# A change to a kernel

A Trainium2 kernel in raw Bass. Each change is traced through the code before it is run; then its result is given, and at the end why.

## The inputs

The reference program's inputs, by name, type and shape:

~~~text
L0_attn_x: float32 [4, 256, 256]
L0_attn_W_in: float32 [1024, 256]
L0_attn_conv_w: float32 [512, 4]
L0_attn_conv_b: float32 [512]
L0_attn_W_x: float32 [160, 512]
L0_attn_W_dt: float32 [512, 128]
L0_attn_b_dt: float32 [512]
L0_attn_A_log: float32 [512, 16]
L0_attn_Dp: float32 [512]
L0_attn_W_out: float32 [256, 512]
L0_ffn_positions: int32 [2, 128]
L0_ffn_ln1_w: float32 [256]
L0_ffn_ln2_w: float32 [256]
L0_ffn_q_w: float32 [3072, 256]
L0_ffn_kv_w: float32 [4160, 256]
L0_ffn_o_w: float32 [256, 2048]
L0_ffn_gate_w: float32 [16, 256]
L0_ffn_w1: float32 [16, 352, 256]
L0_ffn_w2: float32 [16, 256, 176]
L0_ffn_sh_gu_w: float32 [704, 256]
L0_ffn_sh_down_w: float32 [256, 352]
~~~

## The kernel

This version passes the check below. Parts that the changes do not touch are left out, as marked.

~~~python
from contextlib import ExitStack
import numpy as np
import concourse.bass as bass
from concourse import mybir
F32 = mybir.dt.float32
F32R = mybir.dt.float32r
BF16 = mybir.dt.bfloat16
ALU = mybir.AluOpType
ACT = mybir.ActivationFunctionType
AX = mybir.AxisListType
P = 128
BATCH, SEQ, D = 4, 256, 256
T = BATCH * SEQ
TT = T // P
DC = D // P
HALF = T // 2
E_IN = 512
EC = E_IN // P
NS = 16
NTAP = 4
# ... lines 21 to 24 left out
GH = 4
NG = NH // GH
PACK = 1024
NE, EI, TOPK, NSH = 16, 176, 4, 2
SHI = NSH * EI
SH_TILES = (SHI + P - 1) // P
NM_R = NE * EI // P
NM = SH_TILES + NM_R
GM = 5
# ... lines 34 to 37 left out
def banks(ps, first, n=1):
    return ps[:, first:first + n, :].rearrange("p b n -> p (b n)")
PHASES = 4
RING = 8
# ... lines 42 to 48 stand in the diff
PACK_AFTER = (42, 44, 46, 50)
STATS_BEHIND, VARIANCES_AFTER, ROOTS_AFTER, NEWTON_AFTER = 7, 52, 54, 55
SCALE_AFTER = (58, 58, 60, 60)
class Space:
    def __init__(self, nc, keep):
        with ExitStack() as ctx:
            def sb(name, shape, dt=F32):
                return ctx.enter_context(nc.sbuf_tensor(f"m_{name}", shape, dt))
# ... lines 57 to 63 stand in the diff
        with ExitStack() as ctx:
            def parts(name, shape):
                return [ctx.enter_context(nc.sbuf_tensor(f"a_{name}{part}", shape, F32R)) for part in "hl"]
            def sb(name, shape):
                return ctx.enter_context(nc.sbuf_tensor(f"a_{name}", shape, F32))
# ... lines 69 to 79 left out
            def sb(name, shape, dt=F32):
                return ctx.enter_context(nc.sbuf_tensor(f"e_{name}", shape, dt))
# ... lines 82 to 85 left out
            self.wT = sb("wT", [NE, T])
# ... lines 87 to 93 left out
            self.wb = sb("wb", [P, GM, T])
        self.rest = keep["rest"]
        self.fifth = keep["raw"][:, GM - 1, :]
class Rows:
    BANK = ((0, 4), (5, 0))
    def __init__(self, nc, ctx, keep, ps, space):
        def sem(n):
            return ctx.enter_context(nc.semaphore(f"rows_{n}"))
        self.nc, self.keep, self.ps = nc, keep, ps
        self.hi, self.lo = space.rows
# ... lines 104 to 113 left out
    def high(self, act, half, c):
        act.wait_ge(self.turned, 2 * half + c + 1)
        self.nc.scalar.activation(self.hi[:, c, half * HALF:(half + 1) * HALF], self.ps[:, self.BANK[half][c], :],
                                  ACT.Copy, scale=self.keep["ln1"][:, c:c + 1]).then_inc(self.hi_done, 1)
    def low(self, dve, half, c):
        toks = slice(half * HALF, (half + 1) * HALF)
        dve.wait_ge(self.hi_done, 2 * half + c + 1)
        self.nc.vector.scalar_tensor_tensor(out=self.lo[:, c, toks], in0=self.ps[:, self.BANK[half][c], :],
                                            scalar=self.keep["ln1"][:, c:c + 1], in1=self.hi[:, c, toks].bitcast(F32),
                                            op0=ALU.mult, op1=ALU.subtract).then_inc(self.lo_done, 1)
def mamba_block(nc, ctx, d, keep, ps, space, rows):
    def sb(name, shape, dt=F32):
        return ctx.enter_context(nc.sbuf_tensor(name, shape, dt))
    def sem(name):
        return ctx.enter_context(nc.semaphore(name))
# ... lines 129 to 132 left out
    w_x = wl[:, 0:EC * 2 * P].rearrange("p (c n) -> p c n", c=EC)
    dt = wl[:, EC * 2 * P:EC * 2 * P + T]
    w_dt = wl[:, EC * 2 * P + T:EC * 2 * P + T + E_IN]
    w_out = space.fifth.rearrange("p (c n) -> p c n", c=EC)
    chan = sb("m_chan", [P, EC, CH])
# ... lines 138 to 147 stand in the diff
    def decay_of(n):
        if n % 2 == 0:
            return banks(ps, DA_BANK, 2)
# ... lines 151 to 160 left out
    def prod_of(n, i):
        k = n // 2 % 2
        if n < PROD_MOVES:
            at = (2 + k) * UNIT + i * 2 * P
# ... lines 165 to 176 stand in the diff
    dt_ready, dt_sb_ready = sem("m_dt_ready"), sem("m_dt_sb_ready")
    bc_ready, bc_part, bc_rest = sem("m_bc_ready"), sem("m_bc_part"), sem("m_bc_rest")
# ... lines 179 to 202 left out
    x_kept, wh_done, w_done = keep["x_kept"], keep["wh_done"], keep["w_done"]
# ... lines 204 to 206 left out
    def phase(n):
        return n // NS
# ... lines 209 to 214 left out
    def halves(ph):
        half = ph // 2
        return slice(half * HALF, (half + 1) * HALF)
    def pair_of(ph):
        return 2 * (ph % 2)
    def slot(n):
# ... lines 221 to 232 left out
    def sync(sp):
# ... lines 234 to 246 left out
        def load_b(n):
            k = n // 2
            if k >= B_BUFS:
                sp.wait_ge(dbx_ready, k - B_BUFS + 1)
            sp.dma_start(b_sb[:, k % B_BUFS, :], bc_dram[n % NS:n % NS + 1, halves(phase(n))].to_broadcast([P, HALF])
                         ).then_inc(ld_b[k % B_BUFS], 16)
        def load_c(n):
            k = pool_below(n)
            if k >= C_BUFS:
                sp.wait_ge(hcp_ready, k - C_BUFS + 1)
            row = NS + n % NS
            sp.dma_start(c_sb[:, k % C_BUFS, :], bc_dram[row:row + 1, halves(phase(n))].to_broadcast([P, HALF])
                         ).then_inc(ld_c[k % C_BUFS], 16)
# ... lines 260 to 271 left out
    def gpsimd(pool):
# ... lines 273 to 275 left out
        pool.wait_ge(keep["made"], 3)
# ... lines 277 to 292 stand in the diff
        pool.wait_ge(att_zero, 2)
        nc.gpsimd.affine_select(out=identb[:], in_=identb[:], compare_op=ALU.not_equal, fill=1.0, base=0,
                                pattern=[[-1, P]], channel_multiplier=1).then_inc(att_shaped, 1)
# ... lines 296 to 300 left out
        def unit_in(n):
            ph, k = phase(n), n // 2
            pool.wait_ge(ld_b[k % B_BUFS], 16 * (k // B_BUFS + 1))
# ... lines 304 to 307 left out
            nc.gpsimd.tensor_tensor(
                split(slot(n)), du[:, pair_of(ph):pair_of(ph) + 2, halves(ph)],
                b_sb[:, k % B_BUFS:k % B_BUFS + 1, :].to_broadcast([P, 2, HALF]), ALU.mult).then_inc(dbx_ready, 1)
        def times_c(n):
            k = pool_below(n)
            pool.wait_ge(ld_c[k % C_BUFS], 16 * (k // C_BUFS + 1))
# ... lines 314 to 324 left out
        for j in range(GH):
            if j == 1:
                times_c(UNITS - 2)
            pool.wait_ge(wh_done, j + 1)
            if j >= 2:
                pool.wait_ge(scan_done, UNITS - 6 + 2 * j)
            nc.gpsimd.tensor_tensor(space.w[1][:, j, :], keep["raw"][:, j, :], space.w[0][:, j, :].bitcast(F32),
                                    ALU.subtract).then_inc(w_done, 1)
        for half in range(2):
            pool.wait_ge(turned, 2 * half + 2)
            pool.wait_ge(newton, 4 * half + 4)
            for i in range(half * TT // 2, (half + 1) * TT // 2):
                nc.gpsimd.tensor_scalar(x1[:, i, :], hid[:, i, :], stats[:, i, 0:1], norm[:, 1, 0, i:i + 1],
                                        ALU.subtract, ALU.mult).then_inc(kept, 1)
        pool.wait_ge(kept, TT)
        nc.gpsimd.tensor_copy(hid[:], x1[:]).then_inc(hid_ready, 1)
    def tensor(pe):
        def pair(r, steps):
            if r >= Z0:
                pe.wait_ge(pair_free, r - 3)
            elif r == DELTA0 + 3:
                pe.wait_ge(bc_rest, 1)
# ... lines 347 to 349 left out
            for th in range(2):
                if r == 0 and th == 1:
                    pe.wait_ge(ld_x1, 16)
                for k, (lhs, rhs) in enumerate(steps):
                    if (r, th, k) == (0, 0, 1):
                        pe.wait_ge(ld_x0b, 16)
                    mm = nc.tensor.matmul(pair_banks(r)[:, th * HALF:(th + 1) * HALF], lhs,
                                          rhs[:, th * HALF:(th + 1) * HALF], start=(k == 0), stop=(k == len(steps) - 1))
            mm.then_inc(pair_ready, 1)
        def project_in(r, c):
            pair(r, [(w_in[:, k, c * P:(c + 1) * P], xT[:, k, :]) for k in range(DC)])
# ... lines 361 to 367 stand in the diff
            for i in range(TT):
                mm = nc.tensor.transpose(ps[:, TURN_BANK, i * NS:(i + 1) * NS], bc_rows[0:NS, i * P:(i + 1) * P],
                                         ident[0:NS, 0:NS])
# ... lines 371 to 382 left out
        def turn_in(n):
            pe.wait_ge(prod_ready, n // 2 + 1)
            if n == 1:
                pe.wait_ge(pair_free, 3 * EC)
            else:
                pe.wait_ge(scan_done, n - 1)
            for c in range(2):
                for i in range(TT // 2):
                    mm = nc.tensor.transpose(ps[:, IN_BANK + c, i * P:(i + 1) * P], prod_of(n, i)[:, c * P:(c + 1) * P],
                                             ident[:])
            mm.then_inc(in_ready, 1)
        def project_x(c):
            pe.wait_ge(xc_ready, c + 1)
            for o in range(2):
# ... lines 397 to 399 left out
                if c == EC - 1:
                    mm.then_inc(dt_ready if o == 0 else bc_ready, 1)
# ... lines 402 to 412 left out
        for c in range(EC):
            pair(DELTA0 + c, [(w_dt[:, c * P:(c + 1) * P], dt)])
        pe.wait_ge(ld_w2, 16)
        for c in range(EC):
# ... lines 417 to 424 stand in the diff
        def start_y(ph):
            if ph == 0:
                pe.wait_ge(dp_ready, EC)
# ... lines 428 to 439 left out
        def out_tile(i):
            k = i // 2
            if i == 0:
                pe.wait_ge(turn_free, 1 + 2 * EC)
# ... lines 444 to 454 left out
        def first_parts(i):
            if i == 4:
# ... lines 457 to 464 stand in the diff
                start_y(phase(n))
            if by_vector(n):
                pe.wait_ge(hc_ready, vector_below(n + 1))
            else:
                pe.wait_ge(hcp_ready, pool_below(n + 1))
            for c in range(2):
                sum_y(n, c)
        for n in range(UNITS + 2):
# ... lines 473 to 475 left out
                broadcast_c(vector_units[vector_units.index(n - 2) + 1])
# ... lines 477 to 482 stand in the diff
                first_parts(5)
            if n == UNITS + 1:
# ... lines 485 to 492 stand in the diff
                if n - 1 - b in OUT_AT:
# ... lines 494 to 496 left out
        for c in range(2, EC):
            pe.wait_ge(y_done, 2 * PHASES - EC + c + 1)
# ... lines 499 to 502 left out
    def scalar(act):
        act.dma_start(xT[:, 1, 0:HALF], d["xT"][:, 1, 0:HALF]).then_inc(ld_x0b, 16)
        act.wait_ge(ld_chan, 16)
        nc.scalar.activation(negA[:], chan[:, :, NTAP + 3:], ACT.Exp).then_inc(a_exp, 1)
        nc.scalar.preload_act_table_set("silu_and_others")
        act.wait_ge(pads_ready, 1)
        def copy_xp(c):
# ... lines 510 to 512 left out
            nc.scalar.activation(conv[:, c, :], banks(ps, 2 * (c % 2), 2), ACT.Identity, bias=conv_b[c],
                                 scale=taps(c, NTAP - 1)).then_inc(pair_free, 1)
        def silu_xc(c):
            act.wait_ge(conv_step, (NTAP - 1) * (c + 1))
# ... lines 517 to 561 left out
        def product(n):
# ... lines 563 to 565 left out
            if n % NS == 1:
                act.wait_ge(turn_free, 1 + EC * (ph // 2) + pair_of(ph) + 2)
            for i in range(TT // 2):
                tile = ph // 2 * (TT // 2) + i
# ... lines 570 to 589 stand in the diff
        exp_v(2)
# ... lines 591 to 620 left out
        def take_out(k):
            act.wait_ge(o_ready, k + 1)
            nc.scalar.activation(hid[:, 2 * k:2 * k + 2, :].rearrange("p i n -> p (i n)"), ps[:, TURN_BANK, :],
                                 ACT.Copy).then_inc(o_free, 1)
# ... lines 625 to 637 left out
        def keep_row(i):
            act.wait_ge(st, i + 1)
            nc.scalar.activation(hid[:, i, :], ps[:, LATE_BANK[i], 0:D], ACT.Copy).then_inc(x_kept, 1)
# ... lines 641 to 662 left out
        rows.high(act, 0, 0)
        rows.high(act, 0, 1)
        for i in range(TT // 2, TT):
            keep_row(i)
        roots(1)
# ... lines 668 to 673 stand in the diff
            for k in range(NTAP - 1):
                if k:
                    dve.wait_ge(conv_step, (NTAP - 1) * c + k)
                nc.vector.scalar_tensor_tensor(out=out, in0=xpad[:, c, :, k:k + SEQ], scalar=taps(c, k), in1=out,
                                               op0=ALU.mult, op1=ALU.add).then_inc(conv_step, 1)
# ... lines 679 to 688 stand in the diff
                dve.wait_ge(t_ready, c - 1)
# ... lines 690 to 693 left out
            nc.vector.scalar_tensor_tensor(out=spt[:, c % 2, :], in0=spu[:, c % 2, :], scalar=-1.0,
                                           in1=spa[:, c % 2, :], op0=ALU.add, op1=ALU.subtract).then_inc(t_ready, 1)
        def relu_rest(c):
            dve.wait_ge(pair_free, DELTA0 + c + 1)
            dve.wait_ge(t_ready, c + 1)
            nc.vector.tensor_tensor(conv[:, c, :], conv[:, c, :], spt[:, c % 2, :], ALU.subtract).then_inc(rt_ready, 1)
        def sum_delta(c):
            dve.wait_ge(l_ready, c + 1)
# ... lines 702 to 716 stand in the diff
        one_plus(2)
# ... lines 718 to 725 left out
        dve.wait_ge(pair_free, 3 * EC)
# ... lines 727 to 735 left out
        def scan(n):
# ... lines 737 to 745 left out
            nc.vector.tensor_tensor_scan(slot(n), decay_of(n), unit_in, 0.0, ALU.mult, ALU.add).then_inc(scan_done, 1)
# ... lines 747 to 819 left out
    for part, (first, stop) in enumerate(parts):
# ... lines 821 to 838 left out
def inverse_root(nc, dve, stats, col, eps, sq, rc, nw, before=0):
# ... lines 840 to 859 left out
def attention_block(nc, ctx, d, keep, ps, space, rows):
    def sb(name, shape, dt=F32):
        return ctx.enter_context(nc.sbuf_tensor(name, shape, dt))
    def sem(name):
        return ctx.enter_context(nc.semaphore(f"a_{name}"))
# ... lines 865 to 869 left out
    wh_done, w_done, hid_ready = keep["wh_done"], keep["w_done"], keep["hid_ready"]
# ... lines 871 to 894 left out
        first = tile0 + 2 * (u - 4)
# ... lines 896 to 941 left out
    def tensor(pe):
# ... lines 943 to 945 left out
        def project_to(bank, u, j_next, pair_next, tile0):
            if u < 4:
                for c in range(DC):
                    at = ((u // 2) * DC + c) * HD
                    toks = slice((u % 2) * HALF, (u % 2 + 1) * HALF)
# ... lines 951 to 977 left out
        def weigh(n, j, b):
            pe.wait_ge(pl_done, n + 1)
            if not (isinstance(n, int) and n < 2):
                pe.wait_ge(ol_done, n - 1)
            bank, cols = ps[:, 6 + b % 2, :], slice((j % 2) * HD, (j % 2 + 1) * HD)
            vs = [[x[:, j // 2, 2 * b + kt, cols] for x in v] for kt in range(2)]
            three_passes(nc, bank[:, 0:SEQ], vs[0], [x[:, b % 2, 0:2 * P] for x in pT], True, False)
            three_passes(nc, bank[:, P:SEQ], vs[1], [x[:, b % 2, 2 * P:3 * P] for x in pT], False,
                         True).then_inc(o_ready, 1)
# ... lines 987 to 995 left out
        def early_output(i):
            if i == 0:
                pe.wait_ge(r_free, out_unit(LAST, 0))
                pe.wait_ge(ol_done, LAST * (GH * BATCH) + (GH - 1) * BATCH)
                pe.wait_ge(w_done, LAST * GH + 2 * GH - 1)
            last_output(i, range(GH - 1))
        def last_pair(i):
            pe.wait_ge(ol_done, LAST * (GH * BATCH) + (GH - 1) * BATCH + i // 2 + 1)
            if i == 0:
                pe.wait_ge(w_done, LAST * GH + 2 * GH)
# ... lines 1006 to 1010 left out
        pe.wait_ge(w_done, 1)
        first(0)
        pe.wait_ge(rows.lo_done, 2)
        first(1)
        pe.wait_ge(w_done, 2)
# ... lines 1016 to 1024 left out
        pe.wait_ge(rows.lo_done, 4)
# ... lines 1026 to 1030 left out
        def step(g, j):
            n = g * (GH * BATCH) + j * BATCH
            units = units_of(g, j)
            def fill(u):
                if u in units:
                    if u == 0:
                        pe.wait_ge(w_done, g * GH + (j + 2))
                    if u == 4:
                        pe.wait_ge(w_done, g * GH + (2 * (j // 2) + 4))
# ... lines 1040 to 1048 stand in the diff
                turn(n + 2, 2)
                early_output(2)
                weigh(n + 1, j, 1)
# ... lines 1052 to 1061 left out
            fill(1)
            scores(n + 3, j, 3)
# ... lines 1064 to 1071 stand in the diff
            fill(4)
            pe.wait_ge(r_free, unit(g, j, 3) + 1)
            scores(n + BATCH, j + 1, 0)
            weigh(n + 3, j, 3)
# ... lines 1076 to 1086 left out
    def high_of_o(act, n, j, b):
        act.wait_ge(o_ready, n + 1)
        nc.scalar.activation(o[0][:, j, b * SEQ:(b + 1) * SEQ], ps[:, 6 + b % 2, 0:SEQ],
                             ACT.Copy).then_inc(oh_done, 1)
    def scalar(act):
        def high_o(n, j, b):
            high_of_o(act, n, j, b)
        def pack(j, loads, cols=slice(0, PACK)):
            act.wait_ge(ld_w[j], loads)
            nc.scalar.activation(w[0][:, j, cols], raw[:, j, cols], ACT.Copy).then_inc(wh_done, 1)
        def high_of(n, u, bank, out):
            act.wait_ge(r_ready, n + 1)
            nc.scalar.activation(out, bank, ACT.Copy, scale=QSCALE if u < 2 else 1.0).then_inc(rh_done, 1)
        def high(n, u, out):
            high_of(n, u, ring(u), out)
# ... lines 1102 to 1125 left out
        def step(g, j):
# ... lines 1127 to 1145 left out
            fill(1)
            high_p(n + 1, 1)
# ... lines 1148 to 1155 stand in the diff
            high_o(n + 2, j, 2)
            fill(4)
            exps(n + BATCH, 0)
            high_o(n + 3, j, 3)
# ... lines 1160 to 1168 left out
    def vector(dve):
# ... lines 1170 to 1179 left out
        def maxes(n, b):
            dve.wait_ge(s_ready, n + 1)
            if not (isinstance(n, int) and n < BATCH):
                dve.wait_ge(pT_ready, n + (1 - BATCH))
# ... lines 1184 to 1200 left out
        def low_o(n, j, b):
            toks = slice(b * SEQ, (b + 1) * SEQ)
            dve.wait_ge(oh_done, n + 1)
            nc.vector.tensor_tensor(o[1][:, j, toks], ps[:, 6 + b % 2, 0:SEQ], o[0][:, j, toks].bitcast(F32),
                                    ALU.subtract).then_inc(ol_done, 1)
# ... lines 1206 to 1225 left out
        def step(g, j):
# ... lines 1227 to 1256 left out
            low_p(n + 1, 1)
            normalize(n + 2, 2)
# ... lines 1259 to 1266 stand in the diff
            fill(4)
            maxes(n + BATCH, 0)
            maxes(n + (BATCH + 1), 1)
            low_o(n + 3, j, 3)
# ... lines 1271 to 1283 left out
    def scores_over(engine):
        engine.wait_ge(s_ready, NH * BATCH)
    return (sync, gpsimd, tensor, scalar, vector), (late_output, last_high, last_sum, summed, scores_over)
def expert_block(nc, ctx, d, keep, ps, space, xn, after, out):
    def sb(name, shape, dt=F32):
        return ctx.enter_context(nc.sbuf_tensor(name, shape, dt))
    def sem(name):
        return ctx.enter_context(nc.semaphore(f"e_{name}"))
# ... lines 1292 to 1296 left out
    w, a, aw, sg, wT, wb, xr = space.e_w, space.e_a, space.aw, space.sg, space.wT, space.wb, space.xr
    lg, ex, gt, eq, cum, wf = space.routing
    top, cnt, tot = space.top, space.cnt, space.tot
    wt_dram = nc.dram_tensor("wt", (NE, T), F32, kind="Internal").ap()
    late_output, last_high, last_sum, summed, scores_over = after
    stats, ln_w = keep["stats"], keep["ln2"]
    sq_done, log_done, root, mean_sq = sem("squares"), sem("log"), sem("root"), sem("mean_sq")
    newton, scaled, turned = sem("rms_newton"), sem("scaled"), sem("turned")
    hi_done, xn_done = sem("hi_done"), sem("xn_done")
    wh_done, w_done = sem("wh_done"), sem("w_done")
    dh_done, d_done = sem("dh_done"), sem("d_done")
    gh_done, gl_done = sem("gh_done"), sem("gl_done")
    lgT_ready, lgT_done, lg_ready = sem("lgT_ready"), sem("lgT_done"), sem("lg_ready")
# ... lines 1310 to 1315 stand in the diff
    dn_ready, dn_free = sem("dn_ready"), sem("dn_free")
# ... lines 1317 to 1323 left out
    def halves(half):
        return slice(half * HALF, (half + 1) * HALF)
    def turn_bank(half, c):
        return ps[:, 2 + 2 * half + c, :]
    FIRST_TILES = ((0, 0), (1, 0), (0, 1), (1, 1))
    DOWN_AT = [[k] for k in range(GM - 2)] + [[GM - 2, GM - 1], []]
    def sync(sp):
        def load(g, j):
            sp.wait_ge(w_done, g * GM + (j + 1 - GM))
            sp.dma_start(raw[:, j, 0:FPACK], d["expert_w"][g * GM + j]).then_inc(ld_w[j], 16)
        def spread(g, k):
            row = (g * GM + k - SH_TILES) * P
            cut = min(EI - row % EI, P)
# ... lines 1337 to 1349 stand in the diff
            spread(0, k)
        for k in range(SH_TILES):
# ... lines 1352 to 1364 left out
    def gpsimd(pool):
        pool.wait_ge(gh_done, 1)
        nc.gpsimd.tensor_tensor(gate[1][:], gate_raw[:], gate[0][:].bitcast(F32), ALU.subtract).then_inc(gl_done, 1)
        def rest(j, k, cols, high, low):
# ... lines 1369 to 1381 stand in the diff
                    rest(g * GM + kd, kd, slice(2 * D, 3 * D), dh_done, d_done)
                rest(g * GM + (k + GM), k, slice(0, 2 * D), wh_done, w_done)
    def tensor(pe):
# ... lines 1385 to 1393 left out
        def logits(half):
# ... lines 1395 to 1397 left out
            for c in range(DC):
                mm = three_passes(nc, ps[0:NE, 6 + half, :], [x[:, c, :] for x in gate],
                                  [x[:, c, halves(half)] for x in xn], c == 0, c == DC - 1)
            mm.then_inc(lgT_ready, 1)
        def turn_logits():
            pe.wait_ge(lgT_done, 2)
# ... lines 1404 to 1415 stand in the diff
                    elif known and n - 2 < N_SH:
                        pe.wait_ge(aw_done, n - 1)
                    else:
                        pe.wait_ge(up_done, n - (1 + N_SH))
                for c in range(DC):
                    at = o * D + c * P
                    mm = three_passes(nc, ps[:, 2 * o + slot, :], [x[:, k, at:at + P] for x in w],
                                      [x[:, c, toks] for x in xn], c == 0, c == DC - 1)
                mm.then_inc(ready, 1)
        def turn_weights():
# ... lines 1426 to 1442 stand in the diff
            turn(1)
# ... lines 1444 to 1451 stand in the diff
            if first:
                first_tiles()
            for k in range(2 if first else 0, GM):
                for th in range(2):
                    gate_up(g, g * (2 * GM) + (2 * k + th), th, k, th)
# ... lines 1457 to 1463 stand in the diff
        turn(0)
# ... lines 1465 to 1469 left out
    def scalar(act):
        act.wait_ge(keep["made"], 3)
        act.wait_ge(keep["ld_small"], 32)
        nc.scalar.activation(gate[0][:], gate_raw[:], ACT.Copy).then_inc(gh_done, 1)
        def high_w(k, loads):
            act.wait_ge(ld_w[k], loads)
            nc.scalar.activation(w[0][:, k, 0:2 * D], raw[:, k, 0:2 * D], ACT.Copy).then_inc(wh_done, 1)
        def high_d(g, k):
            act.wait_ge(ld_w[k], g * 16 + 32)
            if k == 0 and not (isinstance(g, int) and g == 0):
                act.wait_ge(dn_ready, g * TT)
            nc.scalar.activation(w[0][:, k, 2 * D:3 * D], raw[:, k, 2 * D:3 * D], ACT.Copy).then_inc(dh_done, 1)
        def squares(i):
            summed(act, i)
            nc.scalar.activation(xr[:, i, :], hid[:, i, :], ACT.Square, accum_out=stats[:, i, 0:1]).then_inc(sq_done, 1)
# ... lines 1485 to 1491 left out
        def high_x(half, c):
            act.wait_ge(turned, 2 * half + c + 1)
# ... lines 1494 to 1500 stand in the diff
        for i in range(TT // 2):
# ... lines 1502 to 1510 stand in the diff
        nc.scalar.preload_act_table_set("silu_and_others")
        def take_logits(half):
            act.wait_ge(lgT_ready, half + 1)
            nc.scalar.activation(wT[:, halves(half)], ps[0:NE, 6 + half, :], ACT.Copy).then_inc(lgT_done, 1)
        def silu(n, slot):
# ... lines 1516 to 1518 left out
            nc.scalar.activation(sg[:, slot, :], ps[:, slot, :], ACT.Silu).then_inc(sg_done, 1)
        def high(n, slot, k, th):
            act.wait_ge(aw_done, n + 1)
# ... lines 1522 to 1548 stand in the diff
                first_tiles()
            for k in range(2 if first else 0, GM):
                n = g * (2 * GM) + 2 * k
                silu(n, 0)
# ... lines 1553 to 1563 stand in the diff
            group(g)
        for part, tiles in enumerate(LN_PARTS):
# ... lines 1566 to 1573 left out
    def vector(dve):
# ... lines 1575 to 1579 left out
        def mean_squares(half):
            of = stats[:, tiles_of(half), :]
            dve.wait_ge(sq_done, (half + 1) * TT // 2)
            nc.vector.tensor_scalar(of[:, :, 5], of[:, :, 0], 1.0 / D, RMS_EPS, ALU.mult, ALU.add).then_inc(mean_sq, 1)
# ... lines 1584 to 1612 left out
        def chosen():
            chain(nc.vector.tensor_tensor(gt[:], lg[:], fourth, ALU.is_gt))
            chain(nc.vector.tensor_tensor(eq[:], lg[:], fourth, ALU.is_equal))
            chain(nc.vector.tensor_reduce(cnt[:, :, 0], gt[:], AX.X, ALU.add))
            for i in range(TT):
                m = nc.vector.tensor_tensor_scan(cum[:, i, :], eq[:, i, :], eq[:, i, :], cnt[:, i, 0:1],
                                                 ALU.bypass, ALU.add)
            chain(m)
            chain(nc.vector.tensor_scalar(cum[:], cum[:], float(TOPK), None, ALU.is_le))
            chain(nc.vector.tensor_tensor(eq[:], eq[:], cum[:], ALU.mult))
            chain(nc.vector.tensor_tensor(gt[:], gt[:], eq[:], ALU.add))
        def routing_weights():
            dve.wait_ge(ex_done, 2)
            chain(nc.vector.tensor_tensor(ex[:], ex[:], gt[:], ALU.mult))
            chain(nc.vector.tensor_reduce(tot[:, :, 0], ex[:], AX.X, ALU.add))
            chain(nc.vector.reciprocal(tot[:], tot[:]))
            nc.vector.tensor_tensor(wf[:], ex[:], tot[:].to_broadcast([P, TT, NE]), ALU.mult).then_inc(wf_done, 1)
        def products(g, n, slot, k, th):
            dve.wait_ge(u_ready, n + 1)
            dve.wait_ge(sg_done, n + 1)
            if isinstance(n, int) and n < N_SH:
                if n >= 2:
                    dve.wait_ge(ah_done, n - 1)
                    dve.wait_ge(al_done, n - 1)
                nc.vector.tensor_tensor(aw[:, slot, :], sg[:, slot, :], ps[:, 2 + slot, :], ALU.mult
                                        ).then_inc(aw_done, 1)
                return
            nc.vector.tensor_tensor(sg[:, slot, :], sg[:, slot, :], ps[:, 2 + slot, :], ALU.mult).then_inc(up_done, 1)
# ... lines 1641 to 1646 stand in the diff
                                    ).then_inc(aw_done, 1)
        def low(n, slot, k, th):
            toks = slice(th * HALF, (th + 1) * HALF)
            dve.wait_ge(ah_done, n + 1)
            nc.vector.tensor_tensor(a[1][:, k, toks], aw[:, slot, :], a[0][:, k, toks].bitcast(F32),
                                    ALU.subtract).then_inc(al_done, 1)
        def add_down(g, i):
            dve.wait_ge(dn_ready, g * TT + (i + 1))
            nc.vector.tensor_tensor(hid[:, i, :], hid[:, i, :], ps[:, 6 + i % 2, 0:D], ALU.add).then_inc(dn_free, 1)
        def first_tiles():
# ... lines 1657 to 1659 left out
            low(0, 0, *FIRST_TILES[0])
            products(0, 1, 1, *FIRST_TILES[1])
# ... lines 1662 to 1677 stand in the diff
            if first:
                first_tiles()
            for k in range(3 if first else 0, GM):
                n = g * (2 * GM) + 2 * k
# ... lines 1682 to 1713 left out
    def sb(name, shape, dt=F32):
        return ctx.enter_context(nc.sbuf_tensor(name, shape, dt))
# ... lines 1716 to 1729 left out
        "rest": sb("rest", [P, 3 * HALF]),
# ... lines 1731 to 1738 left out
def program(nc, d, out):
    with ExitStack() as ctx:
        ps = ctx.enter_context(nc.psum_tensor("ps", [P, 8, 512], F32))
        keep = constants(nc, ctx)
        with ExitStack() as part:
            space = Space(nc, keep)
            part.enter_context(nc.sbuf_tensor("shared", [P, SHARED], F32))
            rows = Rows(nc, part, keep, ps, space)
# ... lines 1747 to 1775 left out
def layouts(i):
# ... lines 1777 to 1795 left out
    rows = np.zeros((3, NM * P, D), np.float32)
# ... lines 1797 to 1833 left out
~~~

## The check

Each version is built for the chip and then run in the instruction-level simulator with its race detector on. The run must end, and the outputs must be finite and agree with the reference within bounds. A version can fail by a data race, a semaphore race, a deadlock, NaN or inf, wrong values, a read of memory that it has not written, or a refusal by the build. The simulator fills memory that was never written with NaN and refuses most reads of bytes that still belong to an earlier tile.

## Change 1, to the kernel above

~~~diff
--- before.py
+++ after.py
@@ -42,7 +42,7 @@
 UNITS = PHASES * NS
 UNIT = 2 * HALF
 B_BUFS = C_BUFS = 3
-SHARED = (2 * GH * PACK + EC * BATCH * (SEQ + NTAP - 1) + 4 * EC * T + NS * P // 2 + (B_BUFS + C_BUFS) * HALF
+SHARED = (2 * GH * PACK + EC * BATCH * (SEQ + NTAP - 1) + 4 * EC * T + T + (B_BUFS + C_BUFS) * HALF
           + RING * UNIT)
 TURN_AT = (4, 6, 18, 20, 22, 24)
 OUT_AT = (36, 44, 52, 56)
@@ -57,7 +57,7 @@
             self.first = sb("first", [P, 2, GH * PACK])
             self.xpad = sb("xpad", [P, EC, BATCH, SEQ + NTAP - 1])
             self.conv, self.xc, self.delta, self.du = (sb(n, [P, EC, T]) for n in ("conv", "xc", "delta", "du"))
-            self.sel = sb("sel", [P, NS, P], BF16)
+            self.bcp = sb("bcp", [P, T], F32R)
             self.c_sb = sb("c_sb", [P, C_BUFS, HALF])
             self.b_sb = sb("b_sb", [P, B_BUFS, HALF])
             self.ring = sb("ring", [P, RING, UNIT])
@@ -138,10 +138,11 @@
     negA = sb("m_negA", [P, EC, NS])
     xpad, conv, xc, delta, du = space.xpad, space.conv, space.xc, space.delta, space.du
     z = xpad[:].rearrange("p c b t -> p c (b t)")[:, :, 0:T]
-    bcp = space.rest[:, 0:T // 2].bitcast(BF16)
+    bcp = space.bcp
+    pick, sel = sb("m_pick", [P, NS]), sb("m_sel", [P, NS], F32R)
     dp_diag = space.rest[:, T // 2:T // 2 + EC * P].rearrange("p (c n) -> p c n", c=EC)
     b_T = space.rest[:, T // 2 + EC * P:T // 2 + EC * P + TT * NS].rearrange("p (i s) -> p i s", i=TT)
-    sel, b_sb, c_sb = space.sel, space.b_sb, space.c_sb
+    b_sb, c_sb = space.b_sb, space.c_sb
     bc_rows = wl[0:2 * NS, 0:T]
     ring = space.ring
     DA_BANK, IN_BANK, Y_BANK, TURN_BANK, C_BANK = 4, 6, 2, 0, 1
@@ -165,12 +166,11 @@
             return wh[:, at:at + 2 * P]
         return delta[:, 2 * k + i // 2, i % 2 * 2 * P:(i % 2 + 1) * 2 * P]
     spa, spl, spu, spt = (ring[:, 2 * i:2 * i + 2, :] for i in range(4))
-    bcr = du[:, 0, :]
     yT = conv
     ld_chan, ld_x0, ld_x0b, ld_x1, ld_w0, ld_w1, ld_w2, ld_wx, ld_wdt, ld_wo = (
         sem(f"m_ld_{n}") for n in ("chan", "x0", "x0b", "x1", "w0", "w1", "w2", "wx", "wdt", "wo"))
     pads_ready = sem("m_pads_ready")
-    sel_zero, sel_ready = sem("m_sel_zero"), sem("m_sel_ready")
+    sel_zero, pick_ready, sel_ready = sem("m_sel_zero"), sem("m_pick_ready"), sem("m_sel_ready")
     pair_ready, pair_free = sem("m_pair_ready"), sem("m_pair_free")
     conv_step = sem("m_conv_step")
     xc_ready = sem("m_xc_ready")
@@ -277,16 +277,15 @@
         nc.gpsimd.affine_select(out=ident[:], in_=ident[:], compare_op=ALU.not_equal, fill=1.0, base=0,
                                 pattern=[[-1, P]], channel_multiplier=1).then_inc(keep["shaped"], 1)
         nc.gpsimd.memset(xpad[:, :, :, 0:NTAP - 1], 0.0).then_inc(pads_ready, 1)
-        nc.gpsimd.memset(sel[:], 0.0).then_inc(sel_zero, 1)
+        nc.gpsimd.memset(pick[:], 0.0).then_inc(sel_zero, 1)
         pool.wait_ge(sel_zero, 1)
-        for n, q in enumerate((0, 2, 3)):
+        for n, q in enumerate((0, 2)):
             if n:
-                pool.wait_ge(sel_ready, n)
-            v = sel[32 * q:32 * q + 32, :, :]
+                pool.wait_ge(pick_ready, n)
+            v = pick[32 * q:32 * q + 32, :]
             nc.gpsimd.affine_select(out=v, in_=v, compare_op=ALU.not_equal, fill=1.0, base=-NS,
-                                    pattern=[[-1, NS], [0, P]], channel_multiplier=1
-                                    ).then_inc(sel_ready, 1)
-        pool.wait_ge(sel_ready, 3)
+                                    pattern=[[-1, NS]], channel_multiplier=1).then_inc(pick_ready, 1)
+        pool.wait_ge(pick_ready, 2)
         mask, identb = keep["mask"], keep["identb"]
         nc.gpsimd.memset(identb[:], 0.0).then_inc(att_zero, 1)
         nc.gpsimd.memset(mask[:], 0.0).then_inc(att_zero, 1)
@@ -361,7 +360,7 @@
         def broadcast_c(n):
             if n > 1:
                 pe.wait_ge(hc_ready, vector_below(n))
-            nc.tensor.matmul(ps[:, C_BANK, :], sel[:, n % NS, :], bcp[:, halves(phase(n))],
+            nc.tensor.matmul(ps[:, C_BANK, :], sel[:, n % NS:n % NS + 1].to_broadcast([P, P]), bcp[:, halves(phase(n))],
                              start=True, stop=True).then_inc(c_ready, 1)
         def turn_b():
             pe.wait_ge(keep["shaped"], 1)
@@ -417,8 +416,8 @@
             project_in(Z0 + c, EC + c)
         pe.wait_ge(pair_free, Z0 + 1)
         turn_b()
-        pe.wait_ge(bc_part, 3)
-        pe.wait_ge(sel_ready, 3)
+        pe.wait_ge(bc_rest, 1)
+        pe.wait_ge(sel_ready, 1)
         broadcast_c(1)
         for k in range(2):
             turn_du(k)
@@ -457,8 +456,8 @@
                 pe.wait_ge(lo_done, 1)
             nc.tensor.matmul(ps[:, LATE_BANK[i], 0:D], ident[:], hid[:, i, :], start=True, stop=False,
                              skip_group_check=True)
+        turn_in(1)
         start_y(0)
-        turn_in(1)
         vector_units = [n for n in range(UNITS) if by_vector(n)]
         def sum_unit(n):
             if n and n % NS == 0:
@@ -477,6 +476,8 @@
             if n == UNITS - 2:
                 pe.wait_ge(o_free, N_OUT)
                 rows.turn(pe, 0, 0)
+            if n >= 2:
+                sum_unit(n - 2)
             if n == UNITS:
                 pe.wait_ge(scan_done, UNITS - 1)
                 rows.turn(pe, 0, 1)
@@ -485,8 +486,6 @@
                 pe.wait_ge(scan_done, UNITS)
                 for i in (6, 7):
                     first_parts(i)
-            if n >= 2:
-                sum_unit(n - 2)
             if n % 2 and n + 2 < UNITS:
                 turn_in(n + 2)
             for b in range(2):
@@ -570,20 +569,15 @@
                 mm = nc.scalar.activation(prod_of(n, i), du_T(ph // 2, i)[:, pair_of(ph) * P:(pair_of(ph) + 2) * P],
                                           ACT.Copy, scale=b_T[:, tile, n % NS:n % NS + 1])
             mm.then_inc(prod_ready, 1)
-        def cast_bc(k):
-            act.wait_ge(bc_ready if k == 0 else bc_rest, max(k, 1))
-            rows, src = slice(P // 2 if k == 1 else 3 * P // 4 if k else 0, P), banks(ps, 6, 2) if k == 0 else bcr
-            nc.scalar.activation(bcp[rows, :], src[rows, :], ACT.Copy).then_inc(bc_part, 1)
-        cast_bc(0)
+        act.wait_ge(bc_ready, 1)
+        nc.scalar.activation(bcp[:], banks(ps, 6, 2), ACT.Copy).then_inc(bc_part, 1)
         abs_v(0)
         relu_v(0)
         exp_v(0)
         abs_v(1)
-        cast_bc(1)
         log_u(0)
         relu_v(1)
         exp_v(1)
-        cast_bc(2)
         abs_v(2)
         log_u(1)
         relu_v(2)
@@ -668,6 +662,8 @@
     def vector(dve):
         dve.wait_ge(a_exp, 1)
         nc.vector.tensor_scalar(negA[:], negA[:], -1.0, None, ALU.mult).then_inc(a_ready, 1)
+        dve.wait_ge(pick_ready, 2)
+        nc.vector.tensor_copy(sel[:], pick[:]).then_inc(sel_ready, 1)
         for c in range(EC):
             dve.wait_ge(pair_free, c + 1)
             out = conv[:, c, :].rearrange("p (b t) -> p b t", b=BATCH)
@@ -679,10 +675,10 @@
         dve.wait_ge(keep["shaped"], 1)
         for c in range(EC):
             nc.vector.tensor_scalar(dp_diag[:, c, :], ident[:], d_p[c], None, ALU.mult).then_inc(dp_ready, 1)
-        def rest_bc(k):
-            dve.wait_ge(bc_part, k)
-            rows, src = slice(k * P // 4 + P // 4, P), banks(ps, 6, 2) if k == 1 else bcr
-            nc.vector.tensor_tensor(bcr[rows, :], src[rows, :], bcp[rows, :], ALU.subtract).then_inc(bc_rest, 1)
+        def rest_bc():
+            dve.wait_ge(bc_part, 1)
+            nc.vector.tensor_tensor(bcp[P // 2:P, :], banks(ps, 6, 2)[P // 2:P, :], bcp[P // 2:P, :].bitcast(F32),
+                                    ALU.subtract).then_inc(bc_rest, 1)
         def one_plus(c):
             dve.wait_ge(e_ready, c + 1)
             if c >= 2:
@@ -702,15 +698,12 @@
             dve.wait_ge(rt_ready, c + 1)
             nc.vector.tensor_tensor(delta[:, c, :], conv[:, c, :], spl[:, c % 2, :], ALU.add).then_inc(delta_ready, 1)
         def times_x(c):
-            if c == 0:
-                dve.wait_ge(bc_part, 3)
             dve.wait_ge(delta_ready, c + 1)
             nc.vector.tensor_tensor(du[:, c, :], delta[:, c, :], xc[:, c, :], ALU.mult).then_inc(du_ready, 1)
-        rest_bc(1)
+        rest_bc()
         nc.vector.tensor_copy(bc_rows, banks(ps, 6, 2)[0:2 * NS, :]).then_inc(rows_ready, 1)
         one_plus(0)
         relu_rest(0)
-        rest_bc(2)
         one_plus(1)
         sum_delta(0)
         relu_rest(1)
@@ -1040,9 +1033,9 @@
                     project(unit(g, j, u), u, j + 1, j // 2 + 1, 4 * (j % 2))
             if not units:
                 scores(n + 2, j, 2)
+                early_output(0)
                 turn(n, 0)
                 scores(n + 3, j, 3)
-                early_output(0)
                 turn(n + 1, 1)
                 early_output(1)
                 weigh(n, j, 0)
@@ -1064,8 +1057,8 @@
             turn(n + 1, 1)
             weigh(n, j, 0)
             fill(2)
+            weigh(n + 1, j, 1)
             turn(n + 2, 2)
-            weigh(n + 1, j, 1)
             fill(3)
             turn(n + 3, 3)
             weigh(n + 2, j, 2)
@@ -1148,8 +1141,8 @@
             exps(n + 3, 3)
             high_o(n, j, 0)
             fill(2)
+            high_o(n + 1, j, 1)
             high_p(n + 2, 2)
-            high_o(n + 1, j, 1)
             pack(j, g * 16 + 32, OUT_COLS if isinstance(g, int) and g == NG - 1 else slice(0, PACK))
             fill(3)
             high_p(n + 3, 3)
@@ -1259,8 +1252,8 @@
             normalize(n + 3, 3)
             low_o(n, j, 0)
             fill(2)
+            low_o(n + 1, j, 1)
             low_p(n + 2, 2)
-            low_o(n + 1, j, 1)
             fill(3)
             low_p(n + 3, 3)
             low_o(n + 2, j, 2)
@@ -1310,6 +1303,7 @@
     rt, ex_done = sem("rt"), sem("ex_done")
     wf_done, wT_ready, wT_done, wt_stored = sem("wf_done"), sem("wT_ready"), sem("wT_done"), sem("wt_stored")
     ld_wb = [sem(f"ld_wb{k}") for k in range(GM)]
+    ld_wh = {k: sem(f"ld_wh{k}") for k in range(SH_TILES, GM)}
     g_ready, u_ready = sem("g_ready"), sem("u_ready")
     sg_done, up_done, aw_done = sem("sg_done"), sem("up_done"), sem("aw_done")
     ah_done, al_done = sem("ah_done"), sem("al_done")
@@ -1337,13 +1331,20 @@
             cut = P // 2 if cut == P else cut
             if g > (k < SH_TILES):
                 sp.wait_ge(aw_done, 2 * ((g - 1) * GM + k + 1))
+            if isinstance(g, int) and g == 0:
+                for th, done in ((0, ld_wb[k]), (1, ld_wh[k])):
+                    for lo, hi in ((0, cut), (cut, P)):
+                        e = (row + lo) // EI
+                        sp.dma_start(wb[lo:hi, k, halves(th)], wt_dram[e:e + 1, halves(th)].to_broadcast([hi - lo, HALF])
+                                     ).then_inc(done, 16)
+                return
             for lo, hi in ((0, cut), (cut, P)):
                 e = (row + lo) // EI
                 sp.dma_start(wb[lo:hi, k, :], wt_dram[e:e + 1, :].to_broadcast([hi - lo, T])
                              ).then_inc(ld_wb[k], 16)
         for j in range(GM):
             load(1, j)
-        sp.wait_ge(wT_done, 1)
+        sp.wait_ge(wT_done, 2)
         sp.dma_start(wt_dram, wT[:]).then_inc(wt_stored, 16)
         sp.wait_ge(wt_stored, 16)
         for k in range(SH_TILES, GM):
@@ -1369,13 +1370,13 @@
             pool.wait_ge(high, j + 1)
             nc.gpsimd.tensor_tensor(w[1][:, k, cols], raw[:, k, cols], w[0][:, k, cols].bitcast(F32),
                                     ALU.subtract).then_inc(low, 1)
-        for k in range(2):
+        for k in range(3):
             rest(k, k, slice(0, 2 * D), wh_done, w_done)
         pool.wait_ge(scaled, TT)
+        rest(3, 3, slice(0, 2 * D), wh_done, w_done)
         for i in range(TT):
             nc.gpsimd.tensor_tensor(hid[:, i, :], hid[:, i, :], x1[:, i, :], ALU.add).then_inc(x_added, 1)
-        for k in range(2, GM):
-            rest(k, k, slice(0, 2 * D), wh_done, w_done)
+        rest(4, 4, slice(0, 2 * D), wh_done, w_done)
         with pool.Fori(0, NMG) as g:
             for k in range(GM):
                 for kd in DOWN_AT[k]:
@@ -1404,12 +1405,14 @@
             for i in range(TT):
                 mm = nc.tensor.transpose(ps[:, 6, i * NE:(i + 1) * NE], wT[:, i * P:(i + 1) * P], ident[0:NE, 0:NE])
             mm.then_inc(lg_ready, 1)
-        def gate_up(g, n, slot, k, th):
+        def gate_up(g, n, slot, k, th, between=None):
             toks = slice(th * HALF, (th + 1) * HALF)
             known = isinstance(n, int)
             if th == 0:
                 pe.wait_ge(w_done, g * GM + (k + 1))
             for o, ready in enumerate((g_ready, u_ready)):
+                if o and between:
+                    between()
                 if not (known and n < 2):
                     if o == 0:
                         pe.wait_ge(sg_done, n - 1)
@@ -1426,17 +1429,19 @@
             pe.wait_ge(wf_done, 1)
             for i in range(TT):
                 mm = nc.tensor.transpose(banks(ps, 6, 2)[0:NE, i * P:(i + 1) * P], wf[:, i, :], ident[:])
-            mm.then_inc(wT_ready, 1)
-        def down(g, i):
+                if i % (TT // 2) == TT // 2 - 1:
+                    mm.then_inc(wT_ready, 1)
+        def down(g, i, blocks=range(GM)):
             n = g * TT + i
             if not (isinstance(g, int) and g == 0 and i < 2):
                 pe.wait_ge(dn_free, n - 1)
-            for k in range(GM):
+            for k in blocks:
                 if i in (0, TT // 2):
                     pe.wait_ge(al_done, g * (2 * GM) + (2 * k + (i > 0) + 1))
                 mm = three_passes(nc, ps[:, 6 + i % 2, 0:D], [x[:, k, i * P:(i + 1) * P] for x in a],
                                   [x[:, k, 2 * D:3 * D] for x in w], k == 0, k == GM - 1)
-            mm.then_inc(dn_ready, 1)
+            if GM - 1 in blocks:
+                mm.then_inc(dn_ready, 1)
         def first_tiles():
             summed(pe, 4)
             gate_up(0, 0, 0, *FIRST_TILES[0])
@@ -1444,8 +1449,7 @@
             summed(pe, 6)
             gate_up(0, 1, 1, *FIRST_TILES[1])
             logits(1)
-            gate_up(0, 2, 0, *FIRST_TILES[2])
-            turn_logits()
+            gate_up(0, 2, 0, *FIRST_TILES[2], turn_logits)
             gate_up(0, 3, 1, *FIRST_TILES[3])
         def group(g):
             first = isinstance(g, int) and g == 0
@@ -1457,7 +1461,11 @@
                 if first and k == 2:
                     turn_weights()
             pe.wait_ge(d_done, g * GM + GM)
-            for i in range(TT):
+            if first:
+                for blocks in (range(GM - 1), range(GM - 1, GM)):
+                    for i in range(2):
+                        down(g, i, blocks)
+            for i in range(2 if first else 0, TT):
                 down(g, i)
         for i in range(4, 7):
             late_output(pe, i)
@@ -1494,7 +1502,7 @@
             nc.scalar.activation(xn[0][:, c, halves(half)], turn_bank(half, c), ACT.Copy, scale=ln_w[:, c:c + 1]
                                  ).then_inc(hi_done, 1)
         scores_over(act)
-        for k in range(2):
+        for k in range(3):
             high_w(k, 16)
         last_high(act, 2)
         last_high(act, 3)
@@ -1502,9 +1510,9 @@
             squares(i)
         roots(0)
         squares(4)
-        squares(5)
         for c in range(DC):
             high_x(0, c)
+        squares(5)
         squares(6)
         squares(7)
         roots(1)
@@ -1522,27 +1530,30 @@
             nc.scalar.activation(a[0][:, k, th * HALF:(th + 1) * HALF], aw[:, slot, :], ACT.Copy).then_inc(ah_done, 1)
         def first_tiles():
             take_logits(0)
-            high_w(2, 16)
+            high_w(3, 16)
             silu(0, 0)
             for c in range(DC):
                 high_x(1, c)
             high(0, 0, *FIRST_TILES[0])
+            high_w(4, 16)
             silu(1, 1)
             take_logits(1)
             high(1, 1, *FIRST_TILES[1])
-            high_w(3, 16)
             silu(2, 0)
-            high_w(4, 16)
             high(2, 0, *FIRST_TILES[2])
-            high_d(0, 0)
             silu(3, 1)
             act.wait_ge(rt, 2)
             nc.scalar.activation(ex[:], ex[:], ACT.Exp).then_inc(ex_done, 1)
             nc.scalar.preload_act_table_set("silu_and_others")
             high(3, 1, *FIRST_TILES[3])
-            high_w(0, 32)
-            high_d(0, 1)
-            high_w(1, 32)
+        def late_weights():
+            act.wait_ge(wf_done, 1)
+            for k in range(2):
+                high_d(0, k)
+                high_w(k, 32)
+        def take_weights():
+            act.wait_ge(wT_ready, 1)
+            nc.scalar.activation(wT[:, halves(0)], ps[0:NE, 6, :], ACT.Copy).then_inc(wT_done, 1)
         def group(g):
             first = isinstance(g, int) and g == 0
             if first:
@@ -1553,11 +1564,17 @@
                 if k == GM - 1:
                     high(n, 0, k, 0)
                 silu(n + 1, 1)
+                if first and k == 2:
+                    high(n, 0, k, 0)
+                    take_weights()
+                    high(n + 1, 1, k, 1)
+                    late_weights()
                 for kd in DOWN_AT[k]:
                     high_d(g, kd)
-                if k < GM - 1:
-                    high(n, 0, k, 0)
-                high(n + 1, 1, k, 1)
+                if not (first and k == 2):
+                    if k < GM - 1:
+                        high(n, 0, k, 0)
+                    high(n + 1, 1, k, 1)
                 high_w(k, g * 16 + 32)
         group(0)
         with act.Fori(1, NMG) as g:
@@ -1641,6 +1658,8 @@
             dve.wait_ge(up_done, n + (1 - N_SH))
             dve.wait_ge(ah_done, n - 1)
             dve.wait_ge(al_done, n - 1)
+            if isinstance(g, int) and g == 0 and th == 1:
+                dve.wait_ge(ld_wh[k], 32)
             if th == 0:
                 dve.wait_ge(ld_wb[k], g * 32 + 32 if k >= SH_TILES else g * 32)
             nc.vector.tensor_tensor(aw[:, slot, :], sg[:, slot, :], wb[:, k, th * HALF:(th + 1) * HALF], ALU.mult
@@ -1662,16 +1681,16 @@
             low(1, 1, *FIRST_TILES[1])
             products(0, 2, 0, *FIRST_TILES[2])
             top_logits()
+            chosen()
+            products(0, 3, 1, *FIRST_TILES[3])
+            routing_weights()
             low(2, 0, *FIRST_TILES[2])
-            products(0, 3, 1, *FIRST_TILES[3])
-            chosen()
             low(3, 1, *FIRST_TILES[3])
-            routing_weights()
             products(0, 4, 0, 2, 0)
+            dve.wait_ge(wT_ready, 2)
+            nc.vector.tensor_copy(wT[:, halves(1)], ps[0:NE, 7, :]).then_inc(wT_done, 1)
             low(4, 0, 2, 0)
             products(0, 5, 1, 2, 1)
-            dve.wait_ge(wT_ready, 1)
-            nc.vector.tensor_copy(wT[:], banks(ps, 6, 2)[0:NE, :]).then_inc(wT_done, 1)
             low(5, 1, 2, 1)
         def tiles(g):
             first = isinstance(g, int) and g == 0
~~~

### Trace

1. Inventory, in diff order.
- `SHARED`: `NS * P // 2` becomes `T`; `space.sel` (BF16) becomes `space.bcp` (F32R).
- `bcp` leaves `space.rest`; new `pick`, `sel` [128,16]; `bcr` in `du` goes; new semaphore `pick_ready`.
- Pool builds `pick` in two quadrants.
- `broadcast_c` uses a broadcast column of `sel` into bank 1; its waits become `bc_rest` 1 and `sel_ready` 1.
- `turn_in(1)` and `start_y(0)` swap; `sum_unit(n - 2)` moves below the `UNITS - 2` block.
- ACT has one cast instead of three; DVE has `sel` copy, one `rest_bc`, no `bc_part` 3 wait in `times_x`.
- Attention: `early_output(0)` moves up; `weigh`, `high_o`, `low_o` of n+1 move ahead of n+2 work.
- Experts: `ld_wh`, split `spread(0, k)`, `wT_done` 2, Pool order, `between=turn_logits`, split `wT_ready`, `down` in two block passes, ACT order, `take_weights`, `late_weights`, DVE order.

2. Space. `NS * P // 2` = 1024 floats, and `T` = 1024 floats. The old `sel` was 16·128·2 = 4096 B; `bcp` is 1024·4 = 4096 B, so later tiles keep their offsets. The last reader of those bytes is `broadcast_c` both before and after. `pick` and `sel` add 64 B each per partition.

3. Selection values. `base=-NS`, `pattern=[[-1, NS]]`, multiplier 1 gives p − 16 − s, so 1.0 lies at p = 16 + s: partitions 16..31 and 80..95. The old code used quadrants 0, 2, 3 with remainders taken on 64..127 and 96..127, so the projection repeats its rows there. Now 0..63 hold the high part and 64..127 the remainder, written by `rest_bc` with the same bank operand. High plus low is picked once each; quadrant 3 has zeros in `sel`, and `bcp` there is finite, last written by `rest_bc`.

4. Orders on these. The memset is followed by `sel_zero` 1, the two selects are chained by `pick_ready`, and DVE waits 2 before copying all of `pick` to `sel`. ACT writes `bcp` after `bc_ready`; DVE waits `bc_part` 1, updates and increments `bc_rest`; PE waits `bc_rest` 1. ACT and DVE reads of banks 6 and 7 are ordered by that wait. Is bank 1 free for `broadcast_c(1)` without the late `bc_part` 3? `pe.wait_ge(pair_free, Z0 + 1)` still stands above it, so its earlier pair has been read. The `du` wait protected `bcr`, which no longer exists.

5. Operands. `sel` and `bcp` are both F32R, written as F32R by DVE and ACT. The stationary operand has 128 columns with step 0, the moving one 512 columns; the output is one bank. The Trainium skill (PSUM) allows one bank per matmul. It does not refuse a zero step.

6. PE order in the scan. `turn_in(1)` needs `prod_ready` 1 and `pair_free` 12; neither comes from `start_y`. At n = 64, `sum_unit(62)` now precedes the bank-4 turn. Could it wait on something the turn releases? Pool does `times_c(62)` after `wh_done` 1, which is a pack placed after unit 42, and needs scan 62. The turn is not in that chain. At n = 65 `sum_unit(63)` needs `hc_ready`; the order of the DVE tail is left out, but no printed wait makes unit 63 depend on first parts 6 and 7.

7. `early_output(0)` before `turn(n, 0)`. It waits `ol_done` LAST·16 + 12, the last `low_o` of j = 2. PE issued `weigh(n + 3, j, 3)` at the end of step j = 2, ACT `high_o` and DVE `low_o` sit at the ends of their step 2. `w_done` LAST·4 + 7 needs pack(2), in step 2. No circle. Its bank is in left-out lines; its own `r_free` wait is unchanged.

8. `weigh(n + 1)` before `turn(n + 2)`. It waits `pl_done` n+2, from `low_p(n + 1, 1)`, earlier on DVE, and `ol_done` n, from the previous step. ACT runs `high_o(n + 1)` then `high_p(n + 2)`, DVE likewise. High P for n+2 reuses the slot read by `weigh(n)`, ordered by `high_o(n)`. In the branch without units PE still turns n+2 first, then weighs n+1; nothing between them waits on `high_p(n + 2)`. It closes.

9. Weights spread. k = 3: row 0, cut 64; k = 4: row 128, cut 48, experts 0 and 1. Each half gets two DMAs, 32 on `ld_wb[k]` and 32 on `ld_wh[k]`. DVE waits 32 for th 0 and `ld_wh` 32 for th 1. For g = 1, k = 3 the wait is 64 = 32 + 32. The reload waits `aw_done` 8, covering n = 6 and 7. The Trainium skill (DMA) states that only the full count means all data landed; every wait is for the full count.

10. `wT`. PE increments `wT_ready` after i = 3 (bank 6) and i = 7 (bank 7). ACT reads bank 6 at 1, DVE bank 7 at 2, so no bank is shared. `wT_done` is incremented once by each, and SP waits 2, which needs both. The old logits in `wT` were read by `turn_logits`, before these on PE.

11. First tiles. In `gate_up(0, 2, ...)`, `turn_logits` waits `lgT_done` 2: ACT reaches `take_logits(1)` after `high(0)` and `silu(1)`, both served by n = 0, 1. DVE: `products(3)` needs `al_done` 2, given by `low(0)`, `low(1)`. `products(4)` needs `al_done` 3 and follows `low(2)`. ACT `Exp` follows `silu(3)`, before `high(3)`; DVE `routing_weights` follows `products(3)`. `high(2)` needs `aw_done` 3, given by `products(2)`, which stands before `top_logits` on DVE. The chain's relative order is the same.

12. k = 2. DVE: products 4, wait `wT_ready` 2, copy, low 4, products 5. PE reaches `turn_weights` after `gate_up` 5, needing `sg_done` 4 and `aw_done` 4 only. ACT: silu 4, 5, high 4 (`aw_done` 5), `take_weights`, high 5 (`aw_done` 6). No cycle. `high_w(0, 32)` overwrites weights after `g_ready` 5, past all n ≤ 3 reads. The `high_d` order is 0, 1, 2, 3, 4, as Pool counts.

13. `down`. Passes are i = 0 blocks 0..3, i = 1 blocks 0..3, then block 4 of each, in banks 6 and 7. The start and stop flags fall at k = 0 and 4, and separate banks keep the clears apart. Bank 6 is first overwritten after `d_done` 5, which follows ACT `high_d(0, 4)`, later than `take_weights` in a FIFO queue. Bank 7 follows `al_done` 7, after the DVE copy. `dn_ready` increments only with block 4; i = 2 waits `dn_free` 1, which then comes.

14. Pool and early ACT. `rest(3)` waits `wh_done` 4, from `high_w(3)` in `first_tiles`; that needs the logits and its load `ld_w[3]`, not `x_added`. `high_x(0, c)` before `squares(5)` needs four squares and `roots(0)`. `high_w(2)` now writes `w[0][:, 2]` before `last_high`; which attention bytes lie beneath is in left-out lines, while `scores_over` precedes it as for k = 0 and 1.

15. Forecast: every printed dependency closes. The riskiest new access is `down` starting on banks 6 and 7, closed by `d_done` 5 and `al_done` 7. What remains is the overlay beneath the third early weight block, which no printed line shows as live. A pass is expected.

Verdict before the run: it passes the check (chance of passing: 73 in 100).

### Result

The version passed the check. It also gave the right result on a Trainium2 chip.

## Why change 1 passed

A near version failed with a semaphore race:

~~~text
SemaphoreRace: DVE (I-7316) waits for semaphore $230 e_ld_wb3 >= 32, which can be met by SP (I-277) (incremented it to 16), SP (I-278) (incremented it to 32) and also by SP (I-279) (incremented it to 48), SP (I-280) (incremented it to 64): on hardware the wait may pass after either.
~~~

From that version to this one (the hunks that bear on the fault; one other is left out):

~~~diff
--- before.py
+++ after.py
@@ -1304,4 +1304,5 @@
     wf_done, wT_ready, wT_done, wt_stored = sem("wf_done"), sem("wT_ready"), sem("wT_done"), sem("wt_stored")
     ld_wb = [sem(f"ld_wb{k}") for k in range(GM)]
+    ld_wh = {k: sem(f"ld_wh{k}") for k in range(SH_TILES, GM)}
     g_ready, u_ready = sem("g_ready"), sem("u_ready")
     sg_done, up_done, aw_done = sem("sg_done"), sem("up_done"), sem("aw_done")
@@ -1331,9 +1332,15 @@
             if g > (k < SH_TILES):
                 sp.wait_ge(aw_done, 2 * ((g - 1) * GM + k + 1))
-            for toks in (halves(0), halves(1)) if g == 0 else (slice(0, T),):
-                for lo, hi in ((0, cut), (cut, P)):
-                    e = (row + lo) // EI
-                    sp.dma_start(wb[lo:hi, k, toks], wt_dram[e:e + 1, toks].to_broadcast([hi - lo, toks.stop - toks.start])
-                                 ).then_inc(ld_wb[k], 16)
+            if isinstance(g, int) and g == 0:
+                for th, done in ((0, ld_wb[k]), (1, ld_wh[k])):
+                    for lo, hi in ((0, cut), (cut, P)):
+                        e = (row + lo) // EI
+                        sp.dma_start(wb[lo:hi, k, halves(th)], wt_dram[e:e + 1, halves(th)].to_broadcast([hi - lo, HALF])
+                                     ).then_inc(done, 16)
+                return
+            for lo, hi in ((0, cut), (cut, P)):
+                e = (row + lo) // EI
+                sp.dma_start(wb[lo:hi, k, :], wt_dram[e:e + 1, :].to_broadcast([hi - lo, T])
+                             ).then_inc(ld_wb[k], 16)
         for j in range(GM):
             load(1, j)
@@ -1652,8 +1659,8 @@
             dve.wait_ge(ah_done, n - 1)
             dve.wait_ge(al_done, n - 1)
-            if isinstance(g, int) and g == 0:
-                dve.wait_ge(ld_wb[k], 32 * (th + 1))
-            elif th == 0:
-                dve.wait_ge(ld_wb[k], g * 32 + 64 if k >= SH_TILES else g * 32)
+            if isinstance(g, int) and g == 0 and th == 1:
+                dve.wait_ge(ld_wh[k], 32)
+            if th == 0:
+                dve.wait_ge(ld_wb[k], g * 32 + 32 if k >= SH_TILES else g * 32)
             nc.vector.tensor_tensor(aw[:, slot, :], sg[:, slot, :], wb[:, k, th * HALF:(th + 1) * HALF], ALU.mult
                                     ).then_inc(aw_done, 1)
~~~

The easiest place to break is the split of `spread(0, k)` for k = 3 and 4. Four DMAs now fill the block, two per token half. They signal through `for th, done in ((0, ld_wb[k]), (1, ld_wh[k])):`, so each semaphore receives 2 · 16 = 32 in that group. `products` waits for 32 on `ld_wb[k]` at th 0 and for 32 on `ld_wh[k]` at th 1, each the full count of its own half. The next increments of `ld_wb[3]` wait for `aw_done` 8, after th 0 (n = 6) has passed its wait. The g = 1 wait for 64 is again everything issued so far.

The near version put all four on `ld_wb[k]` and waited for `32 * (th + 1)`. The message shows it: `e_ld_wb3 >= 32` can be met by I-277 and I-278, but also by I-279 and I-280, which raise the same semaphore to 48 and 64. Early completions from the second half could stand in for the first.

The deciding rule is in the message, and the Trainium skill (DMA: Bandwidth & Descriptors) agrees: two DMAs in flight that share one semaphore can satisfy a wait before the first has landed. The near version on a chip: not run.

The trace in hindsight. The forecast was right. Step 9 decided it: it counts 32 on `ld_wb[k]` and 32 on `ld_wh[k]`, 64 = 32 + 32 for g = 1, and the reload behind `aw_done` 8, and asks for the full count each time. It does not spell out that early increments of the second half could fill a shared count. Step 4 on bank 1, step 6 on the end of the scan, step 7 on the bank of `early_output(0)`, and step 14 on the bytes under the third early weight block rested partly on left-out lines. The simulator pass shows that no fault was reported there, and the chip run gave the right result. Step 15 ranked the `down` banks as riskiest, while the near run failed at the weight loads.

To carry over. When a DMA load is split so that a consumer can start on its first part, check that each part has its own semaphore, or that every later part's increments are ordered after the first wait or after the increments which that wait counts.
